# A change to a kernel

A Trainium2 kernel in raw Bass. Each change is traced through the code before it is run; then its result is given, and at the end why.

## The inputs

From the reference program:

~~~python
kernel_name = 'mk_seq_preln_d1_jaxref_r4_f5af25'
~~~

The reference program's inputs, by name, type and shape:

~~~text
L0_attn_x: float32 [4, 1024, 256]
L0_attn_w_qkv: float32 [256, 3072]
L0_attn_w_conv: float32 [16, 1, 13, 1]
L0_attn_w_fc: float32 [1024, 256]
L0_attn_b_fc: float32 [256]
L0_ffn_router_w: float32 [8, 256]
L0_ffn_w_gate: float32 [8, 512, 256]
L0_ffn_w_up: float32 [8, 512, 256]
L0_ffn_w_down: float32 [8, 256, 512]
~~~

## The kernel

This version passes the check below. Parts that the changes do not touch are left out, as marked.

~~~python
import math
from contextlib import ExitStack
import concourse.bass as bass
from concourse import mybir
F32 = mybir.dt.float32
I32 = mybir.dt.int32
U32 = mybir.dt.uint32
ALU = mybir.AluOpType
ACT = mybir.ActivationFunctionType
AX = mybir.AxisListType.X
P = 128
B, N, D = 4, 1024, 256
H, DH, M = 16, 64, 64
INNER = H * DH
J = H // 2
KD = D // P
RT = N // P
ITERS = 6
TAPS = 13
HALO = TAPS // 2
TO = P - 2 * HALO
CT = -(-N // TO)
LAST = N - (CT - 1) * TO
PADN = (CT - 1) * TO + P
NQ = B * J
EPS = 1e-5
E, F = 8, 512
JITTER2 = 0.02
TOK = B * N
REGION = TOK + P
ZROW = E * REGION
NTILE = (2 * TOK + E * (P - 1)) // P + 1
NTILE += -NTILE % 4
ROW = D + 4
QT = B * CT
RSQRT_MAGIC = float(0x5F3759DF)
BIG = 3.0e38
G = 3
STARTED = (
    "c1_sim", "c1_ut", "c2_sim", "c2_x1_0", "c2_x1_1", "c2_conv", "x1n_out0",
    "x1n_out1", "c2_x1tp", "a_xnt_out0", "a_xnt_out1", "a_lm", "c1_tp", "c1_v3mm", "c2_y", "c2_lgmm",
    "c1_exp", "c2_a1", "c2_x1n", "x1_out0", "x1_out1", "a_xnt",
    "c1_e3b", "c1_e3a", "c1_utb", "c1_v3", "i_zt", "c2_sub", "c2_cvt", "c2_lg", "d_free",
)
class Chain:
    def __init__(self, eng, sem):
        self.eng, self.sem, self.base, self.n = eng, sem, 0, 0
    def step(self, ins):
        ins.then_inc(self.sem, 1)
        self.n += 1
    def sync(self):
        self.eng.wait_ge(self.sem, self.base + self.n)
    def link(self, ins):
        self.step(ins)
        self.sync()
    def enter(self, i, per_turn):
        self.start, self.per_turn, self.n0 = self.base + self.n, per_turn, self.n
        self.base, self.n = self.start + i * per_turn, 0
    def leave(self, turns):
        assert self.n == self.per_turn, (self.n, self.per_turn)
        self.base, self.n = self.start + turns * self.per_turn, 0
def layer(nc, x, w_qkv, wq_t, wk_t, conv_band, w_fc, b_fc, router_t, w_gu, w_down, out):
    with ExitStack() as ctx:
        def sb(name, words):
            return ctx.enter_context(nc.sbuf_tensor(name, [P, words], F32))
        def sem(name):
            return ctx.enter_context(nc.semaphore(name))
        def dram(name, shape):
            return nc.dram_tensor(name, shape, F32, kind="Internal").ap()
# ... lines 70 to 73 left out
        def at(start, words):
            return mem[:, start:start + words]
        SQ = NQ * P
# ... lines 77 to 102 left out
        def routing(*dims):
            nonlocal ro
            words = math.prod(dims)
            ro += words
            names = "abc"[:len(dims)]
            return at(ro - words, words).rearrange(f"p ({' '.join(names)}) -> p {' '.join(names)}",
                                                   **dict(zip(names[1:], dims[1:])))
# ... lines 110 to 137 left out
        def take(words):
            nonlocal o
            o += words
            return at(o - words, words)
# ... lines 142 to 156 left out
        small = sb("small", 512)
# ... lines 158 to 181 left out
        ps = ctx.enter_context(nc.psum_tensor("ps", [P, 8 * 512], F32))
        def bank(i, n=1):
            return ps[:, i * 512:(i + n) * 512]
        S = {}
        def s(name):
            if name not in S:
                S[name] = sem(name)
            return S[name]
        def use2(b, t):
            return ((CT + 1 - t % 2) // 2) * b + t // 2 + 1
        def group(b, t):
            return CT // G * b + t // G + 1
        def wait_alone(eng, name, count):
            eng.wait_ge(s(name), count)
            eng.sem_inc(s("passed"), 1)
        def x_loads(b, t):
            return 16 * (2 * group(b, t) + 2 * b + (2 if t // G == CT // G - 1 else 0))
        def pad_region(eng, e):
            n = eng.value_load(n_pad[0:1, e:e + 1].bitcast(I32), min_val=0, max_val=TOK)
            eng.dma_start(xs_d[bass.ds(n + e * REGION, P), :], pad[:, :]).then_inc(s("d_pad_out"), 16)
        def c2_batches(eng, step, steps, ch=None, links=0):
            def body(b, first, last):
                def tile(op, k, t):
                    if t >= k:
                        if not last:
                            op(b, t - k)
                    elif not first:
                        op(b - 1, CT + t - k)
                for t in range(steps if last else CT):
                    step(b, t, lambda op, k: tile(op, k, t), first, last)
# ... lines 212 to 222 left out
        def _(sp):
# ... lines 224 to 240 left out
            with sp.Fori(0, B) as b:
                sp.wait_ge(s("c1_sim"), 1 + J * b)
                sp.dma_start(xnt, xnt_d[b].rearrange("p (k n) -> p k n", k=KD)).then_inc(s("c1_xnt_in"), 16)
                sp.wait_ge(s("c1_ut"), 1 + J * b)
                sp.dma_start(xnb, xna[:, b]).then_inc(s("c1_xn_in"), 16)
            sp.wait_ge(s("c1_sim"), 1 + J * B)
            sp.dma_start(xnt, xnt_d[0].rearrange("p (k n) -> p k n", k=KD)).then_inc(s("c2_xnt_in"), 16)
            sp.wait_ge(s("p_wt_mm"), NQ // 8)
# ... lines 249 to 253 left out
            def down_weights(half):
                es = slice(4 * half, 4 * half + 4)
                sp.dma_start(w_d_s[:, es], w_down[es].rearrange("e p f c -> p e f c")).then_inc(s("wd_in"), 16)
            def dispatch_rows(b, t):
                wait_alone(sp, "d_free", 1 + group(b, t) - 1)
                for i in (t + 1, t + 2):
                    wait_alone(sp, f"x1n_out{i % 2}", 1 + 16 * use2(b, i))
                full = G if t + G < CT else G - 1
                for c in range(2):
                    sp.dma_start(xd[0:TO, 0:full, c, 0:D],
                                 x1n_d[b, TO * t:TO * (t + full), :].rearrange("(v p) c -> p v c", v=full))\
                      .then_inc(s("d_x_in"), 16)
                    if full < G:
                        sp.dma_start(xd[0:LAST, full, c, 0:D], x1n_d[b, TO * (t + full):N, :]).then_inc(s("d_x_in"), 16)
            def batch_columns(b, t):
                sp.wait_ge(s("c2_sim"), 1 + CT * b)
                sp.dma_start(xnt, xnt_d[b].rearrange("p (k n) -> p k n", k=KD)).then_inc(s("c2_xnt_in"), 16)
            def residual_rows(b, t):
                rows, u = (TO if t < CT - 1 else LAST), t % 2
                sp.wait_ge(s(f"c2_x1_{u}"), 1 + use2(b, t) - 1)
                sp.dma_start(xr[0:rows, u], x[b, TO * t:TO * t + rows, :]).then_inc(s(f"c2_xr_in{u}"), 16)
            def c2_loads(b, t, tile, first, last):
                if t == 0 and not first:
                    tile(batch_columns, 0)
                if last and t == 0:
                    sp.wait_ge(s("c2_g1mm"), KD * B)
                    down_weights(1)
                tile(residual_rows, 2)
                if t % G == 0:
                    tile(dispatch_rows, CT)
                if last and t == 2:
                    sp.wait_ge(s("c2_y"), 1 + QT)
                    down_weights(0)
# ... lines 287 to 293 left out
            def expert_rows(i, first):
                for v in range(4):
                    if not first:
                        sp.wait_ge(s(f"m_sc{v}"), 16 * i)
                    r = sp.value_load(t_row[0:1, bass.ds(4 * i + v, 1)].bitcast(I32), min_val=0, max_val=ZROW)
                    sp.dma_start(xs[:, v], xs_d[bass.ds(r, P), :]).then_inc(s(f"m_xs_in{v}"), 16)
# ... lines 300 to 378 left out
            def add_bias(b, t):
                rows, u = (TO if t < CT - 1 else LAST), t % 2
                pool.wait_ge(s(f"c2_xr_in{u}"), 16 * use2(b, t))
                pool.tensor_tensor(xr[0:rows, u], xr[0:rows, u], bfc[0:rows], ALU.add).then_inc(s("c2_xrb"), 1)
            def weigh(b, t):
                u, q = t % 2, CT * b + t
                pool.wait_ge(s("c2_rinv"), q + 1)
                pool.wait_ge(s("c2_conv"), 1 + (q - 1 if t >= 1 else CT * b))
                pool.tensor_tensor(a1[:, u], ex[:, u].rearrange("p (h c) -> p h c", h=H),
                                   ri[:, 16 * u:16 * u + 16].unsqueeze(2).to_broadcast([P, H, M]),
                                   ALU.mult).then_inc(s("c2_a1"), 1)
            def scatter(b, t):
                rows = TO if t < CT - 1 else LAST
                for c in range(2):
                    pool.indirect_dma_start(
                        out=xs_d, out_offset=bass.IndirectOffsetOnAxis(ap=idx[0:rows, t % G, c:c + 1].bitcast(U32), axis=0),
                        in_=xd[0:rows, t % G, c], in_offset=None).then_inc(s("d_sc"), 16)
            def scatter_two(b, t):
                pool.wait_ge(s("d_x_in"), x_loads(b, t))
                wait_alone(pool, "d_meta", group(b, t))
                scatter(b, t - 1)
                scatter(b, t)
            def scatter_last(b, t):
                scatter(b, t)
                pool.wait_ge(s("d_sc"), 32 * G * group(b, t))
                pool.sem_inc(s("d_free"), 1)
            def c2_pool(b, t, tile, first, last):
                tile(add_bias, 2)
                tile(weigh, 0)
                tile(inverse_deviation, 3)
                if t % G == G - 2:
                    tile(scatter_two, CT)
                if t % G == G - 1:
                    tile(scatter_last, CT)
# ... lines 413 to 415 left out
            def add_rows(i, first):
                for v in range(4):
                    if v > 0:
                        pool.wait_ge(s(f"m_sc{v - 1}"), 16 * (i + 1))
                    elif not first:
                        pool.wait_ge(s("m_sc3"), 16 * i)
                    wait_alone(pool, "m_y", 4 * i + v + 1)
                    pool.indirect_dma_start(
                        out=out_rows, out_offset=bass.IndirectOffsetOnAxis(ap=xs[:, v, D + 1:D + 2].bitcast(U32), axis=0),
                        in_=ys[:, v], in_offset=None, bounds_check=TOK - 1, oob_is_err=False,
                        compute_op=ALU.add).then_inc(s(f"m_sc{v}"), 16)
# ... lines 427 to 431 left out
        def _(act):
# ... lines 433 to 464 left out
            act.wait_ge(s("a_xnt_out1"), 1 + 16 * B // 2)
            def c1_tail(b, j):
                q = J * b + j
                act.wait_ge(s("c1_ut"), 1 + q + 1)
                act.wait_ge(s("c1_v3mm"), 1 + q)
                act.activation(utb, bank(6)[:, 0:KD * P].rearrange("p (k c) -> p k c", k=KD), ACT.Copy)\
                   .then_inc(s("c1_utb"), 1)
            with act.Fori(0, B) as b:
# ... lines 473 to 475 left out
                for j in range(J):
# ... lines 477 to 481 left out
                    if j >= 1:
                        c1_tail(b, j - 1)
                    act.wait_ge(s("c1_tp"), 1 + q + 1)
                    act.wait_ge(s("c1_ut"), 1 + q)
                    act.activation(e3t[:, 0:4], bank(4).rearrange("p (t c) -> p t c", t=4), ACT.Copy)\
                       .then_inc(s("c1_e3a"), 1)
                c1_tail(b, J - 1)
            with act.Fori(0, ITERS) as it:
                for g in range(4):
# ... lines 491 to 503 left out
            def store_rows(b, t):
                rows, u, q = (TO if t < CT - 1 else LAST), t % 2, CT * b + t
                act.wait_ge(s(f"c2_x1_{u}"), 1 + use2(b, t))
                act.dma_start(out[b, TO * t:TO * t + rows, :], x1[0:rows, u]).then_inc(s(f"x1_out{u}"), 16)
            def store_norm(b, t):
                rows, u, q = (TO if t < CT - 1 else LAST), t % 2, CT * b + t
                act.wait_ge(s("c2_x1n"), 1 + q + 1)
                act.dma_start(x1n_d[b, TO * t:TO * t + rows, :], x1n[0:rows, u]).then_inc(s(f"x1n_out{u}"), 16)
            def norm_columns(b, t):
                rows, q = (TO if t < CT - 1 else LAST), CT * b + t
                act.wait_ge(s("c2_x1tp"), 1 + q + 1)
                act.wait_ge(s("c2_lgmm"), 1 + q)
                act.activation(x1t[:, :, 0:rows], bank(7)[:, 0:KD * rows].rearrange("p (k c) -> p k c", k=KD),
                               ACT.Copy).then_inc(s("c2_x1t"), 1)
            def g1_out(b, t):
                for k in range(KD):
                    act.wait_ge(s("c2_g1mm"), 2 * b + k + 1)
                    act.activation(g1[:, k], bank(2 * k, 2), ACT.Copy, scale=DH ** -0.5).then_inc(s("c2_g1"), 1)
            def exponentials(b, t):
                act.wait_ge(s("c2_sub"), 1 + CT * b + t + 1)
                act.activation(ex[:, t % 2], ex[:, t % 2], ACT.Exp).then_inc(s("c2_exp"), 1)
            def conv_out(b, t):
                u, q = t % 2, CT * b + t
                act.wait_ge(s("c2_conv"), 1 + q + 1)
                act.wait_ge(s("c2_y"), 1 + (q - 1 if t >= 1 else CT * b))
                act.activation(cvt[:, u], bank(4, 2).rearrange("p (j c) -> p j c", j=J)[:, :, 0:TO],
                               ACT.Copy).then_inc(s("c2_cvt"), 1)
            def gap_exponentials(b, t):
                act.wait_ge(s("d_hot"), group(b, t))
                act.activation(gap_exp, gap, ACT.Exp, scale=-1.0).then_inc(s("d_exp"), 1)
            def c2_act(b, t, tile, first, last):
                if t > 0:
                    tile(exponentials, 0)
                tile(conv_out, 1)
                if t == 0:
                    tile(g1_out, 0)
                    tile(norm_columns, 4)
                    tile(exponentials, 0)
                tile(store_rows, 3)
                tile(store_norm, 4)
                if t > 0:
                    tile(norm_columns, 4)
                if t % G == 0:
                    tile(gap_exponentials, CT)
            c2_batches(act, c2_act, CT)
            act.wait_ge(s("d_size"), 1)
            for e in range(E // 2, E):
                pad_region(act, e)
            def xs_columns(n, v, free):
                act.wait_ge(s("m_xtp"), n + 1)
                if not free:
                    act.wait_ge(s("m_up"), n - 1)
                act.activation(xst[:, v % 2], bank(6)[:, 0:D].rearrange("p (k c) -> p k c", k=KD), ACT.Copy)\
                   .then_inc(s("m_xst"), 1)
            def hidden_columns(n, v, free):
                act.wait_ge(s("m_htp"), n + 1)
                if not free:
                    act.wait_ge(s("m_down"), n - 1)
                act.activation(hidt[:, v % 2], bank(4).rearrange("p (f c) -> p f c", f=4), ACT.Copy)\
                   .then_inc(s("m_ht"), 1)
            def expert_tiles(i, first, last):
                for v in range(4):
                    n = 4 * i + v
                    act.wait_ge(s("m_gate"), n + 1)
                    if not (first and v < 2):
                        act.wait_ge(s("m_hid"), n - 1)
                    act.activation(sil[:, v % 2], bank(v % 2), ACT.Silu).then_inc(s("m_sil"), 1)
                    if not (first and v == 0):
                        hidden_columns(n - 1, v + 3, first and v < 3)
                    if not (last and v == 3):
                        xs_columns(n + 1, v + 1, first and v == 0)
            xs_columns(0, 0, True)
            expert_tiles(0, True, False)
            with act.Fori(1, NTILE // 4 - 1) as i:
                expert_tiles(i, False, False)
            expert_tiles(NTILE // 4 - 1, False, True)
            hidden_columns(NTILE - 1, 3, False)
        @block.vector
        def _(dve):
            ch = Chain(dve, s("dve_chain"))
            def normalise(i, u):
                b = 2 * i + u
                dve.wait_ge(s(f"a_x_in{u}"), 16 * (i + 1))
                for t in range(RT):
                    ch.step(dve.bn_stats(stats[:, t], xbs[:, u, t]))
                wait_alone(dve, "dve_chain", ch.base + ch.n)
                for t in range(RT):
                    ch.step(dve.bn_aggr(mv[:, t], stats[:, t]))
                ch.sync()
                ch.link(dve.tensor_scalar(ve, mv[:, :, 1], EPS, None, ALU.add))
                ch.link(dve.tensor_scalar(rs.bitcast(I32), ve.bitcast(I32), -0.5, RSQRT_MAGIC, ALU.mult, ALU.add))
                for _ in range(3):
                    ch.link(dve.tensor_tensor(tmp, rs, rs, ALU.mult))
                    ch.link(dve.scalar_tensor_tensor(out=tmp, in0=tmp, scalar=-0.5, in1=ve, op0=ALU.mult, op1=ALU.mult))
                    ch.link(dve.scalar_tensor_tensor(out=rs, in0=tmp, scalar=1.5, in1=rs, op0=ALU.add, op1=ALU.mult))
                for t in range(RT):
                    dve.tensor_scalar(xna[:, b, t], xbs[:, u, t], mv[:, t, 0:1], rs[:, t:t + 1],
                                      ALU.subtract, ALU.mult).then_inc(s("a_xn"), 1)
            with dve.Fori(0, B // 2) as i:
                ch.enter(i, 2 * (2 * RT + 11))
                for u in range(2):
                    normalise(i, u)
                ch.leave(B // 2)
            dve.wait_ge(s("consts"), 1)
            for j in range(J):
                dve.wait_ge(s("b_lm"), 2 * j + 1)
                dve.tensor_scalar(q_bd[64:128, j, :, 64:128], bank(2 * j % 8)[64:128, 0:B * M].rearrange("p (b m) -> p b m", b=B),
                                  DH ** -0.5 / (N // M), None, ALU.mult).then_inc(s("b_q_dve"), 1)
                dve.wait_ge(s("b_lm"), 2 * j + 2)
                dve.tensor_scalar(k_bd[64:128, j, :, 64:128],
                                  bank((2 * j + 1) % 8)[64:128, 0:B * M].rearrange("p (b m) -> p b m", b=B),
                                  1.0 / (N // M), None, ALU.mult).then_inc(s("b_k_dve"), 1)
                dve.tensor_scalar(k_st[64:128, j], bank((2 * j + 1) % 8)[64:128, 0:B * M].rearrange("p (b m) -> p b m", b=B),
                                  1.0 / (N // M), None, ALU.mult).then_inc(s("b_k_dve"), 1)
            for g in range(B):
                sl = slice(J * g, J * g + J)
                dve.wait_ge(s("b_sim2"), g + 1)
                pg = bank(g).rearrange("p (q c) -> p q c", q=J)
                ch.link(dve.tensor_reduce(mx2[:, sl], pg, AX, ALU.max))
                dve.tensor_tensor(sm2[:, sl], pg, mx2[:, sl].unsqueeze(2).to_broadcast([P, J, M]), ALU.subtract)\
                   .then_inc(s("b_sub"), 1)
            dve.wait_ge(s("zt_zero"), 1)
            for g in range(B):
                sl = slice(J * g, J * g + J)
                dve.wait_ge(s("b_exp"), g + 1)
                ch.link(dve.tensor_reduce(sm2s[:, sl], sm2[:, sl], AX, ALU.add))
                ch.link(dve.reciprocal(ri2[:, sl], sm2s[:, sl]))
                for hf in range(2):
                    r = slice(64 * hf, 64 * hf + 64)
                    dve.tensor_tensor(zt[r, sl, 64 * hf:64 * hf + 64], sm2[r, sl],
                                      ri2[r, sl].unsqueeze(2).to_broadcast([64, J, M]), ALU.mult).then_inc(s("b_a"), 1)
            dve.wait_ge(s("b_a"), 2 * B)
            for g in range(4):
                dve.wait_ge(s("b_at_tp"), 2 * g + 2)
                dve.tensor_copy(att[:, 8 * g + 4:8 * g + 8], bank(2 * g + 1).rearrange("p (q c) -> p q c", q=4))\
                   .then_inc(s("b_at_dve"), 1)
            ch.link(dve.tensor_reduce(mx2, zt, AX, ALU.add))
            dve.tensor_reduce(zz[:, 0:1], mx2, AX, ALU.max).then_inc(s("b_sums"), 1)
            dve.wait_ge(s("b_at_dve"), 4)
            dve.wait_ge(s("b_at_act"), 4)
            ch.link(dve.tensor_reduce(sm2s, att, AX, ALU.add))
            dve.tensor_reduce(zz[:, 1:2], sm2s, AX, ALU.max).then_inc(s("b_sums"), 1)
            dve.wait_ge(s("b_gmax"), 1)
            ch.link(dve.tensor_tensor(zz[:, 0:1], zz[:, 2:3], zz[:, 3:4], ALU.mult))
            dve.reciprocal(zz[:, 1:2], zz[:, 0:1]).then_inc(s("b_scale"), 1)
            def c1_tail(b, j):
                q, u = J * b + j, j % 2
                dve.wait_ge(s("c1_v3mm"), 1 + q + 1)
                for hf in range(2):
                    r = slice(64 * hf, 64 * hf + 64)
                    dve.tensor_scalar(v3[r, b, j, 64 * hf:64 * hf + 64], bank(7)[r, 64 * hf:64 * hf + 64],
                                      r3[r, u:u + 1], None, ALU.mult).then_inc(s("c1_v3"), 1)
            with dve.Fori(0, B) as b:
                ch.enter(b, 2 * J)
                for j in range(J):
                    u, q = j % 2, J * b + j
                    dve.wait_ge(s("c1_sim"), 1 + q + 1)
                    ch.link(dve.tensor_reduce(mx[:, u:u + 1], bank(2 * u, 2), AX, ALU.max))
                    dve.wait_ge(s("c1_exp"), 1 + (q - 1 if j >= 1 else J * b))
                    dve.tensor_scalar(nmx[:, u:u + 1], mx[:, u:u + 1], -1.0, None, ALU.mult).then_inc(s("c1_nmx"), 1)
                    dve.wait_ge(s("c1_tp"), 1 + q + 1)
                    dve.wait_ge(s("c1_ut"), 1 + q)
                    dve.tensor_copy(e3t[:, 4:8], bank(5).rearrange("p (t c) -> p t c", t=4)).then_inc(s("c1_e3b"), 1)
                    if j >= 1:
                        c1_tail(b, j - 1)
                    dve.wait_ge(s("c1_exp"), 1 + q + 1)
                    ch.link(dve.reciprocal(r3[:, u:u + 1], s3[:, u:u + 1]))
                c1_tail(b, J - 1)
                ch.leave(B)
            def bracket(name_in, count, g, c, eye, dst, name_out):
                dve.wait_ge(s(name_in), count)
                dve.scalar_tensor_tensor(out=dst[:, 8 * g:8 * g + 8], in0=bank(2 * g, 2).rearrange("p (q c) -> p q c", q=8),
                                         scalar=c, in1=eye.unsqueeze(1).to_broadcast([P, 8, P]),
                                         op0=ALU.mult, op1=ALU.add).then_inc(s(name_out), 1)
            with dve.Fori(0, ITERS) as it:
                for g in range(4):
                    bracket("i_azmm", 4 * it + g + 1, g, -1.0, eye7, tt, "i_t1")
                for g in range(4):
                    bracket("i_t1tp", 4 * it + g + 1, g, -1.0, eye7, azt, "i_azt")
                for g in range(4):
                    bracket("i_t1mm", 4 * it + g + 1, g, -1.0, eye15, tt, "i_t2")
                for g in range(4):
                    bracket("i_t2mm", 4 * it + g + 1, g, -0.25, eye13, tt, "i_t3")
            def rows_out(b, t):
                rows, u, q = (TO if t < CT - 1 else LAST), t % 2, CT * b + t
                dve.wait_ge(s("c2_y"), 1 + q + 1)
                dve.wait_ge(s("c2_xrb"), q + 1)
                dve.wait_ge(s(f"x1_out{u}"), 1 + 16 * (use2(b, t) - 1))
                dve.wait_ge(s("c2_x1n"), 1 + (q - 1 if t >= 1 else CT * b))
                dve.tensor_tensor(x1[0:rows, u], bank(6)[0:rows, 0:D], xr[0:rows, u], ALU.add)\
                   .then_inc(s(f"c2_x1_{u}"), 1)
            def statistics(b, t):
                rows, u = (TO if t < CT - 1 else LAST), t % 2
                dve.wait_ge(s(f"c2_x1_{u}"), 1 + use2(b, t))
                ch.step(dve.bn_stats(st2[0:rows, u], x1[0:rows, u]))
                wait_alone(dve, "dve_chain", ch.base + ch.n)
                ch.link(dve.bn_aggr(mv2[0:rows, u], st2[0:rows, u]))
                ch.link(dve.tensor_scalar(zz[:, 4 + u:5 + u], mv2[:, u, 1:2], EPS, None, ALU.add))
                dve.tensor_scalar(rs2[:, u:u + 1].bitcast(I32), zz[:, 4 + u:5 + u].bitcast(I32), -0.5, RSQRT_MAGIC,
                                  ALU.mult, ALU.add).then_inc(s("c2_guess"), 1)
            def norm_rows(b, t):
                rows, u, q = (TO if t < CT - 1 else LAST), t % 2, CT * b + t
                dve.wait_ge(s("c2_rs"), q + 1)
                dve.wait_ge(s(f"x1n_out{u}"), 1 + 16 * (use2(b, t) - 1))
                dve.wait_ge(s("c2_x1tp"), 1 + (q - 1 if t >= 1 else CT * b))
                dve.tensor_scalar(x1n[0:rows, u], x1[0:rows, u], mv2[0:rows, u, 0:1], rs2[0:rows, u:u + 1],
                                  ALU.subtract, ALU.mult).then_inc(s("c2_x1n"), 1)
            def logits_out(b, t):
                rows, q = (TO if t < CT - 1 else LAST), CT * b + t
                dve.wait_ge(s("c2_lgmm"), 1 + q + 1)
                dve.tensor_copy(logits[0:rows, t], bank(7)[0:rows, 256:256 + E]).then_inc(s("c2_lg"), 1)
            for g in range(NQ // 4):
                dve.wait_ge(s("p_mm"), g + 1)
                dve.tensor_copy(pm[:, g // 2, 4 * (g % 2):4 * (g % 2) + 4],
                                bank(2 + 2 * (g % 2), 2).rearrange("p (s c) -> p s c", s=4)).then_inc(s("p_pm"), 1)
            ch.step(dve.memset(mv2, 1.0))
            ch.step(dve.memset(logits, 0.0))
            for v in (ecol, ebase, t_tau[:, :]):
                ch.step(dve.tensor_copy(v, v.bitcast(I32)))
            ch.sync()
            ch.link(dve.tensor_copy(run[:, :], ebase))
            ec = lambda a: a.unsqueeze(1).to_broadcast([P, G, E])
            bc = lambda a: a.unsqueeze(2).to_broadcast([P, G, E])
            def choices(b, t):
                dve.wait_ge(s("c2_lg"), 1 + CT * b + t + G)
                lg = logits[:, t:t + G]
                ch.link(dve.scalar_tensor_tensor(out=ab, in0=lg, scalar=-1.0, in1=lg, op0=ALU.mult, op1=ALU.max))
                for c in range(2):
                    if c == 1:
                        ch.link(dve.scalar_tensor_tensor(out=t2, in0=one_hot[:, 0], scalar=-BIG, in1=lg,
                                                         op0=ALU.mult, op1=ALU.add))
                        lg = t2
                    ch.link(dve.tensor_reduce(top[:, c], lg, AX, ALU.max))
                    ch.link(dve.tensor_tensor(gap[:, c], bc(top[:, c]), lg, ALU.subtract))
                    ch.link(dve.scalar_tensor_tensor(out=t1, in0=gap[:, c], scalar=0.0, in1=ec(ecol),
                                                     op0=ALU.is_equal, op1=ALU.mult))
                    ch.link(dve.tensor_reduce(first_e, t1, AX, ALU.min))
                    ch.link(dve.tensor_tensor(one_hot[:, c], bc(first_e), ec(ecol), ALU.is_equal))
                ch.link(dve.tensor_tensor(t1, one_hot[:, 0], one_hot[:, 1], ALU.add))
                full = G if t + G < CT else G - 1
                if full < G:
                    ch.link(dve.tensor_scalar(hot[:, full], t1[:, full], validf[:, 3:4], None, ALU.mult))
                dve.tensor_scalar(hot[:, 0:full], t1[:, 0:full], validf[:, 2:3], None, ALU.mult).then_inc(s("d_hot"), 1)
            def take_counts(b, t):
                dve.wait_ge(s("d_cnt"), group(b, t))
                dve.tensor_copy(cnt, bank(7)[:, 272:272 + 2 * G * E].rearrange("p (r v e) -> p r v e", r=2, v=G))\
                   .then_inc(s("d_taken"), 1)
            def slots(b, t):
                t -= 1
                dve.wait_ge(s("d_exp"), group(b, t))
                for c in range(2):
                    ch.link(dve.tensor_tensor(t1, ab, bc(top[:, c]), ALU.max))
                    ch.link(dve.scalar_tensor_tensor(out=t1, in0=t1, scalar=JITTER2, in1=gap[:, c],
                                                     op0=ALU.mult, op1=ALU.is_ge))
                    ch.link(dve.tensor_tensor(t1, t1, gap_exp[:, c], ALU.mult))
                    ch.link(dve.tensor_reduce(weight[:, :, c], t1, AX, ALU.add))
                ch.link(dve.reciprocal(weight, weight))
                dve.wait_ge(s("d_taken"), group(b, t))
                for v in range(G):
                    ch.step(dve.tensor_tensor(pos[:, v], cnt[:, 0, v], run[:, :], ALU.add))
                    ch.link(dve.tensor_tensor(run[:, :], cnt[:, 1, v], run[:, :], ALU.add))
                for c in range(2):
                    ch.link(dve.tensor_tensor(t1, one_hot[:, c], pos, ALU.mult))
                    ch.link(dve.tensor_reduce(slot[:, :, c], t1, AX, ALU.add))
                dve.wait_ge(s("d_free"), 1 + group(b, t) - 1)
                ch.step(dve.tensor_copy(xd[:, :, :, D], weight))
                ch.step(dve.tensor_copy(xd[:, :, :, D + 1].bitcast(I32), tokid[:, t:t + G].bitcast(I32)))
                ch.step(dve.tensor_copy(idx.bitcast(I32), slot))
                ch.sync()
                dve.tensor_scalar(tokid[:, t:t + G].bitcast(I32), tokid[:, t:t + G].bitcast(I32), float(N), None,
                                  ALU.add).then_inc(s("d_meta"), 1)
            def less_max(b, t):
                u, q = t % 2, CT * b + t
                m, sc = mx[:, 16 * u:16 * u + 16], bank(2 * u, 2).rearrange("p (h c) -> p h c", h=H)
                dve.wait_ge(s("c2_sim"), 1 + q + 1)
                ch.link(dve.tensor_reduce(m, sc, AX, ALU.max))
                dve.wait_ge(s("c2_a1"), 1 + (q - 1 if t >= 1 else CT * b))
                dve.tensor_tensor(ex[:, u].rearrange("p (h c) -> p h c", h=H), sc,
                                  m.unsqueeze(2).to_broadcast([P, H, M]), ALU.subtract).then_inc(s("c2_sub"), 1)
            def inverse_sums(b, t):
                u, q = t % 2, CT * b + t
                sums, inv = sm[:, 16 * u:16 * u + 16], ri[:, 16 * u:16 * u + 16]
                dve.wait_ge(s("c2_exp"), q + 1)
                ch.link(dve.tensor_reduce(sums, ex[:, u].rearrange("p (h c) -> p h c", h=H), AX, ALU.add))
                if t in (0, CT - 1):
                    ch.link(dve.reciprocal(inv, sums))
                    dve.tensor_scalar(inv, inv, validf[:, t // (CT - 1):t // (CT - 1) + 1], None, ALU.mult)\
                       .then_inc(s("c2_rinv"), 1)
                else:
                    dve.reciprocal(inv, sums).then_inc(s("c2_rinv"), 1)
            def c2_dve(b, t, tile, first, last):
                if t == 3:
                    tile(norm_rows, 4)
                tile(rows_out, 3)
                if t > 0:
                    tile(less_max, 0)
                if t % G == 1:
                    tile(take_counts, CT)
                tile(logits_out, 5)
                if t != 3:
                    tile(norm_rows, 4)
                tile(statistics, 3)
                if t == 0:
                    tile(choices, CT)
                    tile(less_max, 0)
                tile(inverse_sums, 0)
                if t % G == 0 and t > 0:
                    tile(choices, CT)
                if t % G == 1:
                    tile(slots, CT)
            c2_batches(dve, c2_dve, CT, ch, CT * 5 + 2 + CT // G * (13 + 22) + 1)
            dve.wait_ge(s("c2_conv"), 1 + QT)
            dve.wait_ge(s("c2_sim"), 1 + QT)
            dve.wait_ge(s("d_meta"), group(B - 1, CT - 1))
            ch.link(dve.tensor_tensor(n_e, run[:, :], ebase, ALU.subtract))
            dve.tensor_copy(n_pad[:, :].bitcast(I32), n_e).then_inc(s("d_size"), 1)
            ch.link(dve.tensor_scalar(te.bitcast(I32), n_e, float(P - 1), None, ALU.add))
            ch.link(dve.tensor_scalar(te.bitcast(I32), te.bitcast(I32), 7, None, ALU.logical_shift_right))
            ch.link(dve.tensor_copy(nt, te.bitcast(I32)))
            ch.link(dve.tensor_copy(te, nt))
            src, dst, sh = te, tb, 1
            while sh < E:
                ch.step(dve.tensor_copy(dst[:, 0:sh], src[:, 0:sh]))
                ch.link(dve.tensor_tensor(dst[:, sh:], src[:, sh:], src[:, 0:E - sh], ALU.add))
                src, dst, sh = dst, src, 2 * sh
            ends = src
            ch.link(dve.tensor_tensor(tc, ends, nt, ALU.subtract))
            ch.link(dve.scalar_tensor_tensor(out=tc, in0=tc, scalar=-float(P), in1=ebase, op0=ALU.mult, op1=ALU.add))
            big = ex[:, 0, 0:NTILE * E].rearrange("p (t e) -> p t e", t=NTILE)
            tbc = lambda a: a.unsqueeze(2).to_broadcast([P, NTILE, E])
            tec = lambda a: a.unsqueeze(1).to_broadcast([P, NTILE, E])
            ch.link(dve.tensor_tensor(big, tbc(t_tau[:, :]), tec(ends), ALU.is_ge))
            ch.link(dve.tensor_reduce(t_eid[:, :], big, AX, ALU.add))
            ch.link(dve.tensor_scalar(t_a[:, :], t_eid[:, :], -float(E), None, ALU.add))
            ch.link(dve.tensor_tensor(big, tbc(t_a[:, :]), tec(ecol), ALU.is_equal))
            ch.link(dve.tensor_tensor(big, big, tec(tc), ALU.mult))
            ch.link(dve.tensor_reduce(t_row[:, :], big, AX, ALU.add))
            ch.link(dve.scalar_tensor_tensor(out=t_row[:, :], in0=t_tau[:, :], scalar=float(P), in1=t_row[:, :],
                                             op0=ALU.mult, op1=ALU.add))
            ch.link(dve.tensor_scalar(t_a[:, :], t_a[:, :], 0.0, None, ALU.is_equal))
            ch.link(dve.tensor_scalar(t_tau[:, :], t_row[:, :], -1.0, float(ZROW), ALU.mult, ALU.add))
            ch.link(dve.tensor_tensor(t_tau[:, :], t_tau[:, :], t_a[:, :], ALU.mult))
            ch.link(dve.tensor_tensor(t_row[:, :].bitcast(I32), t_row[:, :], t_tau[:, :], ALU.add))
            ch.link(dve.tensor_scalar(t_eid[:, :].bitcast(I32), t_eid[:, :], float(E - 1), None, ALU.min))
            dve.memset(t_a[:, 0:1], 0.0).then_inc(s("d_tab"), 1)
            def expert_out(i, n, v, free):
                dve.wait_ge(s("m_down"), n + 1)
                if not free:
                    dve.wait_ge(s(f"m_sc{v}"), 16 * i)
                dve.tensor_scalar(ys[:, v], bank(5)[:, 0:D], xs[:, v, D:D + 1], None, ALU.mult).then_inc(s("m_y"), 1)
            def expert_tiles(i, first, second):
                for v in range(4):
                    n = 4 * i + v
                    dve.wait_ge(s("m_sil"), n + 1)
                    dve.wait_ge(s("m_up"), n + 1)
                    if not (first and v < 2):
                        dve.wait_ge(s("m_htp"), n - 1)
                    dve.tensor_tensor(hid[:, v % 2], sil[:, v % 2], bank(2 + v % 2), ALU.mult).then_inc(s("m_hid"), 1)
                    if v > 0:
                        expert_out(i, n - 1, v - 1, first)
                    elif not first:
                        expert_out(i - 1, n - 1, 3, second)
            expert_tiles(0, True, False)
            expert_tiles(1, False, True)
            with dve.Fori(2, NTILE // 4) as i:
                expert_tiles(i, False, False)
            expert_out(NTILE // 4 - 1, NTILE - 1, 3, False)
        @block.tensor
        def _(pe):
            pe.wait_ge(s("a_consts"), 1)
            idt = ident[:, :]
            for b in range(B):
                for half in range(2):
                    pe.wait_ge(s("a_xnt"), 1 + 4 * b)
                    pe.wait_ge(s("a_lm"), 1 + b)
                    for t in range(4):
                        pe.wait_ge(s("a_xn"), RT * b + 4 * half + t + 1)
                        for k in range(KD):
                            mm = pe.transpose(bank(2 * half + k)[:, t * P:(t + 1) * P],
                                              xna[:, b, 4 * half + t, k * P:(k + 1) * P], idt)
                    mm.then_inc(s("a_tp"), 1)
                for t in range(RT):
                    for k in range(KD):
                        mm = pe.matmul(bank(4)[:, k * M + RT * t:k * M + RT * (t + 1)], xna[:, b, t, k * P:(k + 1) * P],
                                       sums16[:, :], start=True, stop=True)
                mm.then_inc(s("a_lmmm"), 1)
            pe.wait_ge(s("consts"), 1)
            pe.wait_ge(s("a_lm"), 1 + B)
            pe.wait_ge(s("a_xnt"), 1 + 4 * B)
            pe.wait_ge(s("w_qk_in"), 16)
            for j in range(J):
                for c in range(2):
                    n = 2 * j + c
                    if n >= 8:
                        for e_ in ("act", "dve"):
                            pe.wait_ge(s(f"b_{'qk'[c]}_{e_}"), (1 + c) * (j - 3))
                    for k in range(KD):
                        mm = pe.matmul(bank(n % 8)[:, 0:B * M], wqk[:, k, c * INNER + j * P:c * INNER + (j + 1) * P],
                                       xm[:, k], start=(k == 0), stop=(k == KD - 1))
                    mm.then_inc(s("b_lm"), 1)
            for e_ in ("act", "dve"):
                pe.wait_ge(s(f"b_q_{e_}"), J)
                pe.wait_ge(s(f"b_k_{e_}"), 2 * J)
            for g in range(B):
                for j in range(J):
                    mm = pe.matmul(bank(g)[:, j * M:(j + 1) * M], q_bd[:, j, g], k_st[:, j, g], start=True, stop=True)
                mm.then_inc(s("b_sim2"), 1)
            pe.wait_ge(s("b_a"), 2 * B)
            pe.wait_ge(s("b_sub"), B)
            for n in range(8):
                for q in range(4):
                    mm = pe.transpose(bank(n)[:, q * P:(q + 1) * P], zt[:, 4 * n + q], idt)
                mm.then_inc(s("b_at_tp"), 1)
            pe.wait_ge(s("w_in"), 16 * 5)
            pe.wait_ge(s("b_at_dve"), 4)
            pe.wait_ge(s("b_at_act"), 4)
            def c1_sim(b, j):
                q, u = J * b + j, j % 2
                pe.wait_ge(s("c1_exp"), 1 + (q - 1 if j >= 1 else J * b))
                for half in range(2):
                    for k in range(KD):
                        mm = pe.matmul(bank(2 * u + half), g3[:, k, j * P:(j + 1) * P],
                                       xnt[:, k, HALO + 512 * half:HALO + 512 * half + 512],
                                       start=(k == 0), stop=(k == KD - 1))
                mm.then_inc(s("c1_sim"), 1)
            def c1_v3(b, j):
                q = J * b + j
                pe.wait_ge(s("c1_utb"), 1 + q + 1)
                pe.wait_ge(s("c1_v3"), 1 + 2 * q)
                for k in range(KD):
                    mm = pe.matmul(bank(7)[:, 0:P], utb[:, k], wv[:, k, j * P:(j + 1) * P],
                                   start=(k == 0), stop=(k == KD - 1))
                mm.then_inc(s("c1_v3mm"), 1)
            with pe.Fori(0, B) as b:
                pe.wait_ge(s("c1_exp"), 1 + J * b)
                for k in range(KD):
                    for j in range(J):
                        mm = pe.matmul(bank(2 * k, 2)[:, j * P:(j + 1) * P], wkt[:, j, k * P:(k + 1) * P],
                                       q_bd[:, j, b], start=True, stop=True)
                    mm.then_inc(s("c1_g3mm"), 1)
                pe.wait_ge(s("c1_g3"), KD * b + KD)
                pe.wait_ge(s("c1_xnt_in"), 16 * (b + 1))
                c1_sim(b, 0)
                for j in range(J):
                    u, q = j % 2, J * b + j
                    if j < J - 1:
                        c1_sim(b, j + 1)
                    pe.wait_ge(s("c1_exp"), 1 + q + 1)
                    pe.wait_ge(s("c1_e3a"), 1 + q)
                    pe.wait_ge(s("c1_e3b"), 1 + q)
                    for t in range(RT):
                        mm = pe.transpose(bank(4 + t // 4)[:, (t % 4) * P:(t % 4 + 1) * P],
                                          ex[:, u, t * P:(t + 1) * P], idt)
                    mm.then_inc(s("c1_tp"), 1)
                    if j >= 1:
                        c1_v3(b, j - 1)
                    else:
                        pe.wait_ge(s("c1_xn_in"), 16 * (b + 1))
                        pe.wait_ge(s("c1_utb"), 1 + q)
                    pe.wait_ge(s("c1_e3a"), 1 + q + 1)
                    pe.wait_ge(s("c1_e3b"), 1 + q + 1)
                    for k in range(KD):
                        for t in range(RT):
                            mm = pe.matmul(bank(6)[:, k * P:(k + 1) * P], xnb[:, t, k * P:(k + 1) * P], e3t[:, t],
                                           start=(t == 0), stop=(t == RT - 1))
                    mm.then_inc(s("c1_ut"), 1)
                c1_v3(b, J - 1)
            pe.wait_ge(s("c1_v3"), 1 + 2 * NQ)
            pe.wait_ge(s("v3_zero"), 1)
            pe.wait_ge(s("i_z0"), 2)
            def products(lhs, rhs, waits, name):
                for g in range(4):
                    for w, n in waits:
                        pe.wait_ge(s(w), n + g)
                    for q in range(8 * g, 8 * g + 8):
                        o_ = ps[:, q * P:(q + 1) * P]
                        mm = pe.transpose(o_, lhs[:, q], idt) if rhs is None else \
                            pe.matmul(o_, lhs[:, q], rhs[:, q], start=True, stop=True)
                    mm.then_inc(s(name), 1)
            with pe.Fori(0, ITERS) as it:
                pe.wait_ge(s("i_zt"), 1 + 4 * it)
                products(att, z, (), "i_azmm")
                products(tt, None, (("i_t1", 4 * it + 1),), "i_t1tp")
                products(azt, tt, (("i_azt", 4 * it + 1),), "i_t1mm")
                products(azt, tt, (("i_t2", 4 * it + 1),), "i_t2mm")
                products(zt, tt, (("i_t3", 4 * it + 1),), "i_zmm")
                products(z, None, (("i_z", 4 * it + 1),), "i_ztp")
            def landmark_values(g):
                pe.wait_ge(s("i_zt"), 1 + 4 * (ITERS - 1) + g // 2 + 1)
                if g >= 2:
                    pe.wait_ge(s("p_wt"), g - 1)
                for i in range(4):
                    q = 4 * g + i
                    mm = pe.matmul(bank(g % 2)[:, i * P:(i + 1) * P], v3[:, q // J, q % J], zt[:, q], start=True, stop=True)
                mm.then_inc(s("p_wt_mm"), 1)
            landmark_values(0)
            for g in range(NQ // 4):
                if g < NQ // 4 - 1:
                    landmark_values(g + 1)
                pe.wait_ge(s("p_wt"), g + 1)
                if g < 2:
                    pe.wait_ge(s("i_zt"), 1 + 4 * (ITERS - 1) + g + 2)
                else:
                    pe.wait_ge(s("p_pm"), g - 1)
                for i in range(4):
                    q = 4 * g + i
                    mm = pe.matmul(bank(2 + 2 * (g % 2), 2)[:, i * D:(i + 1) * D], wts[:, g % 2, i], wfc[:, q % J],
                                   start=True, stop=True)
                mm.then_inc(s("p_mm"), 1)
            pe.wait_ge(s("p_pm"), NQ // 4)
            def c2_sim(b, t):
                q, u = CT * b + t, t % 2
                pe.wait_ge(s("c2_sub"), 1 + (q - 1 if t >= 1 else CT * b))
                for half in range(2):
                    for k in range(KD):
                        mm = pe.matmul(bank(2 * u + half), xnt[:, k, TO * t:TO * t + P], g1[:, k, 512 * half:512 * half + 512],
                                       start=(k == 0), stop=(k == KD - 1))
                mm.then_inc(s("c2_sim"), 1)
            def c2_tp(b, t):
                rows, u, q = (TO if t < CT - 1 else LAST), t % 2, CT * b + t
                pe.wait_ge(s("c2_x1n"), 1 + q + 1)
                pe.wait_ge(s("c2_lg"), 1 + q)
                for k in range(KD):
                    mm = pe.transpose(bank(7)[:, k * rows:(k + 1) * rows], x1n[0:rows, u, k * P:(k + 1) * P],
                                      ident[0:rows, 0:rows])
                mm.then_inc(s("c2_x1tp"), 1)
            def c2_lg(b, t):
                rows, q = (TO if t < CT - 1 else LAST), CT * b + t
                pe.wait_ge(s("c2_x1t"), q + 1)
                for k in range(KD):
                    mm = pe.matmul(bank(7)[0:rows, 256:256 + E], x1t[:, k, 0:rows], rw[:, k * E:(k + 1) * E],
                                   start=(k == 0), stop=(k == KD - 1))
                mm.then_inc(s("c2_lgmm"), 1)
            def c2_g1(b, t):
                pe.wait_ge(s("c2_sub"), 1 + CT * b)
                for k in range(KD):
                    for j in range(J):
                        mm = pe.matmul(bank(2 * k, 2)[:, j * P:(j + 1) * P], wqt[:, j, k * P:(k + 1) * P],
                                       k_bd[:, j, b], start=True, stop=True)
                    mm.then_inc(s("c2_g1mm"), 1)
            def c2_first_sim(b, t):
                pe.wait_ge(s("c2_g1"), KD * b + KD)
                pe.wait_ge(s("c2_xnt_in"), 16 * (b + 1))
                c2_sim(b, 0)
            def c2_conv(b, t):
                u, q = t % 2, CT * b + t
                if t == 0:
                    pe.wait_ge(s("band_ok"), 1)
                pe.wait_ge(s("c2_a1"), 1 + q + 1)
                pe.wait_ge(s("c2_cvt"), 1 + q)
                for h in range(H):
                    c = 64 * (h % 2)
                    mm = pe.matmul(bank(4, 2)[c:c + 64, (h // 2) * P:(h // 2) * P + TO], a1[:, u, h], band[:, h],
                                   start=True, stop=True)
                mm.then_inc(s("c2_conv"), 1)
            def c2_y(b, t):
                rows, u, q = (TO if t < CT - 1 else LAST), t % 2, CT * b + t
                pe.wait_ge(s("c2_cvt"), 1 + q + 1)
                if t >= 1:
                    pe.wait_ge(s(f"c2_x1_{1 - u}"), 1 + use2(b, t - 1))
                else:
                    pe.wait_ge(s("c2_x1_0"), 1 + use2(b, 0) - 1)
                for j in range(J):
                    mm = pe.matmul(bank(6)[0:rows, 0:D], cvt[:, u, j, 0:rows], pm[:, b, j],
                                   start=(j == 0), stop=(j == J - 1))
                mm.then_inc(s("c2_y"), 1)
            def c2_counts(b, t):
                pe.wait_ge(s("d_hot"), group(b, t))
                for r, rows_of in enumerate((tri, ones)):
                    mm = pe.matmul(bank(7)[:, 272 + r * G * E:272 + (r + 1) * G * E], rows_of[:, :],
                                   hot.rearrange("p v e -> p (v e)"), start=True, stop=True)
                mm.then_inc(s("d_cnt"), 1)
            def counts_taken(b, t):
                pe.wait_ge(s("d_taken"), group(b, t))
            def c2_pe(b, t, tile, first, last):
                if t > 0:
                    tile(c2_sim, 0)
                tile(c2_lg, 5)
                if t % G == 1:
                    tile(c2_counts, CT)
                if t == 1:
                    tile(c2_y, 2)
                    tile(c2_conv, 1)
                else:
                    tile(c2_conv, 1)
                    if t == 0:
                        tile(c2_g1, 0)
                    tile(c2_y, 2)
                if t % G == 1:
                    tile(counts_taken, CT)
                tile(c2_tp, 4)
                if t == 0:
                    tile(c2_first_sim, 0)
            c2_batches(pe, c2_pe, CT)
            pe.wait_ge(s("wgu_in"), 16 * KD)
            pe.wait_ge(s("wd_in"), 32)
            pe.wait_ge(s("d_tab"), 1)
            def expert(n):
                return pe.value_load(t_eid[0:1, bass.ds(n, 1)].bitcast(I32), min_val=0, max_val=E - 1)
            def x_columns(i, n, v, free):
                pe.wait_ge(s(f"m_xs_in{v}"), 16 * (i + 1))
                if not free:
                    pe.wait_ge(s("m_xst"), n)
                for k in range(KD):
                    mm = pe.transpose(bank(6)[:, k * P:(k + 1) * P], xs[:, v, k * P:(k + 1) * P], idt)
                mm.then_inc(s("m_xtp"), 1)
            def hidden(c, e, u):
                for k in range(KD):
                    mm = pe.matmul(bank(2 * c + u), xst[:, u, k], w_gu_s[:, e, k, c], start=(k == 0), stop=(k == KD - 1))
                mm.then_inc(s(("m_gate", "m_up")[c]), 1)
            def h_columns(n, u, free):
                pe.wait_ge(s("m_hid"), n + 1)
                if not free:
                    pe.wait_ge(s("m_ht"), n)
                for f in range(4):
                    mm = pe.transpose(bank(4)[:, f * P:(f + 1) * P], hid[:, u, f * P:(f + 1) * P], idt)
                mm.then_inc(s("m_htp"), 1)
            def down(e, n, u, free):
                pe.wait_ge(s("m_ht"), n + 1)
                if not free:
                    pe.wait_ge(s("m_y"), n)
                for f in range(4):
                    mm = pe.matmul(bank(5)[:, 0:D], hidt[:, u, f], w_d_s[:, e, f], start=(f == 0), stop=(f == 3))
                mm.then_inc(s("m_down"), 1)
# ... lines 1128 to 1151 left out
_OUT = (B, N, D)
def kernel(**inputs):
# ... lines 1154 to 1178 left out
    for name in list(arrays):
        arrays[name] = np.ascontiguousarray(arrays[name])
        args.append(nc.dram_tensor(name, arrays[name].shape, mybir.dt.from_np(arrays[name].dtype), kind="ExternalInput").ap())
    args.append(nc.dram_tensor("out", _OUT, F32, kind="ExternalOutput").ap())
# ... lines 1183 to 1186 left out
~~~

## The check

Each version is built for the chip and then run in the instruction-level simulator with its race detector on. The run must end, and the outputs must be finite and agree with the reference within bounds. A version can fail by a data race, a semaphore race, a deadlock, NaN or inf, wrong values, a read of memory that it has not written, or a refusal by the build. The simulator fills memory that was never written with NaN and refuses most reads of bytes that still belong to an earlier tile.

## Change 1, to the kernel above

~~~diff
--- before.py
+++ after.py
@@ -661,13 +661,14 @@
                     ch.link(dve.tensor_reduce(mx[:, u:u + 1], bank(2 * u, 2), AX, ALU.max))
                     dve.wait_ge(s("c1_exp"), 1 + (q - 1 if j >= 1 else J * b))
                     dve.tensor_scalar(nmx[:, u:u + 1], mx[:, u:u + 1], -1.0, None, ALU.mult).then_inc(s("c1_nmx"), 1)
+                    if j >= 2:
+                        c1_tail(b, j - 2)
                     dve.wait_ge(s("c1_tp"), 1 + q + 1)
                     dve.wait_ge(s("c1_ut"), 1 + q)
                     dve.tensor_copy(e3t[:, 4:8], bank(5).rearrange("p (t c) -> p t c", t=4)).then_inc(s("c1_e3b"), 1)
-                    if j >= 1:
-                        c1_tail(b, j - 1)
                     dve.wait_ge(s("c1_exp"), 1 + q + 1)
                     ch.link(dve.reciprocal(r3[:, u:u + 1], s3[:, u:u + 1]))
+                c1_tail(b, J - 2)
                 c1_tail(b, J - 1)
                 ch.leave(B)
             def bracket(name_in, count, g, c, eye, dst, name_out):
@@ -946,8 +947,8 @@
                 c1_sim(b, 0)
                 for j in range(J):
                     u, q = j % 2, J * b + j
-                    if j < J - 1:
-                        c1_sim(b, j + 1)
+                    if j == 0:
+                        c1_sim(b, 1)
                     pe.wait_ge(s("c1_exp"), 1 + q + 1)
                     pe.wait_ge(s("c1_e3a"), 1 + q)
                     pe.wait_ge(s("c1_e3b"), 1 + q)
@@ -955,6 +956,8 @@
                         mm = pe.transpose(bank(4 + t // 4)[:, (t % 4) * P:(t % 4 + 1) * P],
                                           ex[:, u, t * P:(t + 1) * P], idt)
                     mm.then_inc(s("c1_tp"), 1)
+                    if 0 < j < J - 1:
+                        c1_sim(b, j + 1)
                     if j >= 1:
                         c1_v3(b, j - 1)
                     else:
~~~

### Trace

1. The hunks, in order.
 - DVE, phase c1: at j >= 2, `c1_tail(b, j - 2)` is added between the `nmx` write and the wait on `c1_tp`. It touches bank 7, `r3`, `v3`, and semaphores `c1_v3mm` and `c1_v3`.
 - DVE: the tail for j-1 after the `e3t[:, 4:8]` copy goes. `c1_tail(b, J - 2)` is added after the loop.
 - PE: before the transposes, only j = 0 issues a sim, `c1_sim(b, 1)`.
 - PE: for 0 < j < J-1, `c1_sim(b, j + 1)` moves behind the transposes. It touches banks 2u and 2u+1, `g3`, `xnt` and `c1_sim`.

2. Counts, with J = 8. The DVE tails in the loop cover 0..5 at j = 2..7, then 6 and 7 follow: eight tails in ascending order, two increments each. PE sims are 0, then 1 at j = 0, then 2..7 at j = 1..6, also eight. `ch.enter(b, 2 * J)` expects 16 chain steps; each j links one max and one reciprocal, and the tail links none. Every total is kept.

3. Does a delayed tail read the wrong `r3` column? Tail j-2 reads column (j-2)%2 = j%2, which reciprocal j overwrites. At j = 2, tail 0 reads column 0 before `ch.link(dve.reciprocal(r3[:, u:u + 1], ...))` of the same trip. At j = 7, tail 5 reads column 1 before reciprocal 7. After the loop, tail 6 reads column 0 and tail 7 column 1. The next batch's reciprocal 0 comes behind both. The Trainium skill's VectorE page says the next op starts only when the pipe empties and warns only of read-after-write. The order here is write-after-read, with the `e3t` copy between inside the loop. The read-after-write side is closed by the link's sync on each reciprocal.

4. Can bank 7 be overwritten before the later tail reads it? PE at trip j runs `c1_v3(b, j - 1)`, which waits `c1_v3 >= 1 + 2*(q-1)`, q being the trip's index. For b = 0, j = 2, that is 3: the starting 1 plus both halves of tail 0. v3mm(1) therefore starts only after tail 0 has read. After the loop, v3(7) waits for 15, which tail 6 supplies. Both the data hazard and the bank conflict close on this wait.

5. Does that wait now form a cycle? Tail 0 in DVE trip 2 needs sim 2, exp 0 and `c1_v3mm >= 2`.
 - PE trip 1 issues tp(1), sim(2), v3(0), ut(1). sim(2) waits `c1_exp >= 2`, exp 0. v3(0) waits utb(0) and the initial `c1_v3` of 1.
 - ACT writes utb(0) in `c1_tail(b, 0)` of its trip 1, before e3a(1), needing ut(0) and `c1_v3mm >= 1`.
 - ut(1) needs e3b(1), which DVE trip 1 issues with no tail before it.
 Tail 0 can run.

6. Middle trip, j = 4. DVE tail 2 needs v3mm(2), issued in PE trip 3. That needs utb(2) from ACT trip 3 and tail 1 from DVE trip 3, ahead of e3b(3). PE trip 4 then issues tp(4), sim(5) on exp 3, and v3(3) on tail 2 and utb(3). DVE issues e3b(4) only after tail 2, whose matmul precedes tp(4). Nothing points forward.

7. Last trip and turn. PE j = 7 issues tp(7), v3(6), ut(7); v3(6) needs tail 5, done in DVE trip 7 ahead of e3b(7). DVE then takes exp 7 and reciprocal 7, tail 6 on v3mm(6), and tail 7 on v3mm(7), which needs tail 6 and utb(7). In batch 1, v3(0) waits `c1_v3 >= 17`, met by the end of batch 0. No cycle appears.

8. Do the moved sims break score banks or `ex`? sim(j+1) shares banks with sim(j-1). Its wait `c1_exp >= 1 + q` proves exp j-1; DVE's max j-1 precedes that exp through `c1_nmx`. ACT's exp waits are in the lines left out, but its reuse of `ex[:, u]` at j+1 against transposes j-1 only gains order: sim(j+1) now follows tp(j) as well. Matmuls complete in program order, by the skill's TensorE page.

9. Remaining buffers. `utb` is protected by ACT's wait on v3mm(j-2). Bank 6 is rewritten by ut(j) only after v3(j-1) waited on utb(j-1), or on `c1_utb >= 1 + q` at j = 0. `xnt` is reloaded after `c1_sim >= 1 + J*b`, every sim of the prior batch. `s3` and `nmx` keep their order, since reciprocal j-2 still precedes nmx j. Each `v3` block is still written once, and PE still waits `c1_v3 >= 1 + 2 * NQ` before use.

10. No hazard survives. The riskiest access is the deferred bank 7 read in tail j-2, closed by `pe.wait_ge(s("c1_v3"), 1 + 2 * q)`; the `r3` column is saved by placing the tail before the reciprocal. The forecast is a pass.

Verdict before the run: it passes the check (chance of passing: 93 in 100).

### Result

The version failed with a data race.

~~~text
RaceCondition: Single-core race (core 0)
WRITE(small) without proper synchronization with prior op READ(small) which is DVE instruction #209, but this WRITE is only synchronized with DVE instructions through #208.
Prior Instruction I-3072 : DVE TensorScalarPtr out=[dt.float32@mem_set:R[DVE_tmp_3070][[50500, 64], [1, 64]]] in=[dt.float32@ps_set+3584:[[4096, 64], [1, 64]], dt.float32@small_set+224:[[512, 64], [1, 1]]] op0=AluOpType.mult reverse0=False op1=AluOpType.bypass reverse1=False apply_transpose=False is_tensor_scalar_addr=False is_scalar_tensor_tensor=False is_tensor_tensor_scan=False negate_second_output=False  update:S[c1_v3]++1
Current Instruction I-3084 : DVE Reciprocal wait:S[c1_exp]>=R[DVE_tmp_3054] out=[dt.float32@small_set+224:[[512, 128], [1, 1]]] in=[dt.float32@small_set+222:[[512, 128], [1, 1]]]  update:S[dve_chain]++1
~~~

## Trying a fix

The prior operation, DVE #209 (I-3072), reads bank 7 at `ps_set+3584` and the scalar at `small_set+224`, and increments `c1_v3`: the first half of `c1_tail(b, j - 2)`. The current one, I-3084, is the reciprocal that overwrites that `r3` column. At j = 2 both use column 0. Its `c1_exp` wait proves exp j, hence the `nmx` write before the tail, #208, but neither tail half; the second has the same gap. Before the change, the linked max stood between a tail and the next reciprocal of its column. Step 3 took queue order for completion. The reciprocal needs both halves complete: tails 0 to q-2 raise `c1_v3` to 1 + 2 * (q - 1). A wait there keeps the tail's place. Columns reused across batches stay covered by the next batch's linked max.

~~~diff
--- before.py
+++ after.py
@@ -667,4 +667,6 @@
                     dve.wait_ge(s("c1_ut"), 1 + q)
                     dve.tensor_copy(e3t[:, 4:8], bank(5).rearrange("p (t c) -> p t c", t=4)).then_inc(s("c1_e3b"), 1)
+                    if j >= 2:
+                        dve.wait_ge(s("c1_v3"), 1 + 2 * (q - 1))
                     dve.wait_ge(s("c1_exp"), 1 + q + 1)
                     ch.link(dve.reciprocal(r3[:, u:u + 1], s3[:, u:u + 1]))
~~~

At j = 2 in batch 0 the wait asks for 3, the starting 1 plus both halves of tail 0, so both `r3` reads end before the reciprocal. The two increments are already issued on DVE, so no cycle arises, and later `c1_v3` increments follow the wait. Chain counts stay at 16. The remaining risk is a second race behind the moved sims or in left-out ACT lines; the printed waits cover the banks, so a pass is likely. Chance of passing: 92 in 100.

The patched version passed the check.

The run confirms that waiting for both tail halves before the reciprocal clears the race, and that no other fault follows; the patched version was not run on a chip. It cures the fault for the check and keeps both moves. It gives up starting reciprocal j before tail j-2 completes. The cause's "hence the `nmx` write" and the forecast's "the printed waits cover the banks" rest on ACT's `c1_nmx` wait, which is likely but left out.

## Why change 1 failed

The rule comes from the message: this WRITE must be synchronised with the prior READ of the same bytes, even though both are on one engine. Before the change a second route also covered tail j-1: reciprocal j+1 stood behind tail j's `c1_v3mm` wait, whose matmul had waited `c1_v3 >= 1 + 2*q`. VectorE is strict FIFO, and at least the `e3t` copy stands between either tail half and the reciprocal.

On a chip. Only the checker objects to this; by the code and the pages no harm to the result on a chip follows (not run).

The trace in hindsight. Step 3 went wrong. It quoted the exact pair and closed it with "The order here is write-after-read, with the `e3t` copy between inside the loop", without looking for a wait that proves the tail complete. The chain's sync counts only `dve_chain`, which the tail never steps, and in trip j the linked max stands ahead of tail j-2, so it cannot cover it. The step also overstated the VectorE page, which adds that a next op that is not held starts before the pipe has emptied.

Its remark that the next batch's reciprocal 0 "comes behind both" names only program order, but that turn is covered: the next batch's max 0 stands behind tails 6 and 7 in the DVE queue, and its `ch.link` waits for it.

Step 4 proved bank 7 safe through PE's wait, and that proof holds, but it says nothing of `r3`. Step 10 wrongly let placement before the reciprocal stand for `r3`. The patched version adds the missing wait on `c1_v3` and changes no count of steps 2 and 5 to 7.

To carry over. When a consumer is moved in raw code, find for every operand it reads a wait or an explicit drain ahead of the next overwrite that proves the read complete, whichever engine writes; this race detector does not accept VectorE program order for write-after-read.
